# A change to a kernel

A Trainium2 kernel in Tile for eight cores. Each change is traced through the code before it is run; then its result is given, and at the end why.

## The inputs

From the reference program:

~~~python
kernel_name = 'mk_adj_preln_d2_adj_r2_c30c23'
~~~

The reference program's inputs, by name, type and shape, before any split over the cores:

~~~text
x: bfloat16 [8, 1024, 128]
adj: bfloat16 [1024, 1024]
L0_gnn_W: bfloat16 [128, 128]
L0_gnn_b_lin: bfloat16 [128]
L0_gnn_b: bfloat16 [128]
L1_gnn_Wc: bfloat16 [128, 128]
L1_gnn_bc: bfloat16 [128]
L1_gnn_g1: bfloat16 [128]
L1_gnn_be1: bfloat16 [128]
L1_gnn_Wq: bfloat16 [128, 128]
L1_gnn_Wk: bfloat16 [128, 128]
L1_gnn_Wv: bfloat16 [128, 128]
L1_gnn_Wo: bfloat16 [128, 128]
L1_gnn_bo: bfloat16 [128]
L1_gnn_g2: bfloat16 [128]
L1_gnn_be2: bfloat16 [128]
L1_gnn_W1: bfloat16 [128, 256]
L1_gnn_b1: bfloat16 [256]
L1_gnn_W2: bfloat16 [256, 128]
L1_gnn_b2: bfloat16 [128]
L1_gnn_g3: bfloat16 [128]
L1_gnn_be3: bfloat16 [128]
~~~

## The kernel

This version passes the check below.

~~~python
from concourse import bass, mybir
from concourse.masks import make_identity
from concourse.libnrt import ArmIdentity
from concourse.replica_groups import get_dma_mask_from_physical
BF = mybir.dt.bfloat16
F32 = mybir.dt.float32
I32 = mybir.dt.int32
AF = mybir.ActivationFunctionType
ALU = mybir.AluOpType
P = 128
NT = 8
N = 1024
D = 128
H = 4
EPS = 1e-5
L0_SHIFT = 50.0
CHEB_STEPS = 4
RHO = 0.6
WARM = 11
LAG = 6
REP = 32
POOL_MASKS = (16, 18, 20, 23, 25, 27)
CHUNKS = ((0, 4), (4, 2), (6, 2))
def input_shard_spec():
    return {"x": (("core_a", "core_b", "hbm"), None, None)}
def kernel(tc, ins, outs):
    nc = tc.nc
    out = outs[0]
    with (
        tc.tile_pool(name="const", bufs=1) as cp,
        tc.tile_pool(name="work", bufs=2) as wp,
        tc.tile_pool(name="prob", bufs=8) as pp,
        tc.tile_pool(name="small", bufs=4) as sp,
        tc.tile_pool(name="psS", bufs=2, space=bass.MemoryType.PSUM) as psS,
        tc.tile_pool(name="psB", bufs=3, space=bass.MemoryType.PSUM) as psB,
        tc.tile_pool(name="psE", bufs=1, space=bass.MemoryType.PSUM) as psE,
    ):
        def S_ps(dt=F32):
            return psS.tile([P, 1024], dt, name="ps_s", tag="s")
        def S_1(shape, dt=F32):
            return S_ps(dt)[:, 0 : shape[1]]
        def B_ps(shape=(P, 512), dt=F32):
            return psB.tile(list(shape), dt, name="ps_b", tag="b")
        def E_ps(shape=(P, 512), dt=F32):
            return psE.tile(list(shape), dt, name="ps_e", tag="e")
        def const(name, shape, dt=BF):
            return cp.tile(list(shape), dt, name=name)
        x_sb = const("x_sb", [P, NT, D])
        for c, (t0, nb) in enumerate(CHUNKS):
            eng = nc.scalar if c == 0 else nc.sync
            eng.dma_start(out=x_sb[:, t0 : t0 + nb], in_=ins["x"][0, t0 * P : (t0 + nb) * P].rearrange("(p t) d -> p t d", t=nb))
        nc.scalar.preload_act_table_set("natural_log_exp_and_others")
        ident = const("ident", [P, P])
        make_identity(nc, ident[:])
        ones = const("ones", [P, P])
        nc.vector.memset(ones[:], 1.0)
        wide = const("wide", [P, 512])
        nc.vector.memset(wide[:], 0.0)
        ps = E_ps()
        for _ in range(WARM):
            nc.tensor.matmul(ps[:], lhsT=ones[:], rhs=wide[:], start=True, stop=True)
        def keep_warm(ps, n):
            for _ in range(n):
                nc.tensor.matmul(ps[:, 0:512], lhsT=ones[:], rhs=wide[:], start=True, stop=True)
        W0 = const("W0", [P, D])
        nc.sync.dma_start(out=W0[:], in_=ins["L0_gnn_W"][:, :])
        def col(name, key):
            n = ins[key].shape[0] // P
            raw = const(name + "_raw", [P, n])
            nc.sync.dma_start(out=raw[:], in_=ins[key][:].rearrange("(t p) -> p t", p=P))
            t = const(name, [P, n], F32)
            nc.gpsimd.tensor_copy(out=t[:], in_=raw[:])
            return t
        def row(name, key):
            t = const(name, [P, D])
            nc.sync.dma_start(out=t[:], in_=ins[key][:].partition_broadcast(P))
            return t
        A = const("A", [P, NT, N])
        for t in range(NT):
            nc.sync.dma_start(out=A[:, t], in_=ins["adj"][t * P : (t + 1) * P, :])
            if t == 0:
                blin_c = col("blin_c", "L0_gnn_b_lin")
        blin_r = row("blin_r", "L0_gnn_b_lin")
        b_r = row("b_r", "L0_gnn_b")
        wts = {}
        for k in ("Wc", "Wq", "Wk", "Wv", "Wo"):
            wts[k] = const(k, [P, D])
            nc.sync.dma_start(out=wts[k][:], in_=ins["L1_gnn_" + k][:, :])
        bc_r = row("bc_r", "L1_gnn_bc")
        g1c = col("g1c", "L1_gnn_g1")
        be1c = col("be1c", "L1_gnn_be1")
        bo_c = col("bo_c", "L1_gnn_bo")
        g2c = col("g2c", "L1_gnn_g2")
        be2c = col("be2c", "L1_gnn_be2")
        W1 = const("W1", [P, 256])
        nc.sync.dma_start(out=W1[:], in_=ins["L1_gnn_W1"][:, :])
        W2 = const("W2", [P, 2, D])
        nc.sync.dma_start(out=W2[:], in_=ins["L1_gnn_W2"][:, :].rearrange("(t p) d -> p t d", p=P))
        b1c = col("b1c", "L1_gnn_b1")
        b2c = col("b2c", "L1_gnn_b2")
        g3_r = row("g3_r", "L1_gnn_g3")
        be3_r = row("be3_r", "L1_gnn_be3")
        onesf = const("onesf", [P, P], F32)
        nc.vector.memset(onesf[:], 1.0)
        mhalf = const("mhalf", [P, NT], F32)
        nc.vector.memset(mhalf[:], -0.5)
        sh_t = const("sh_t", [P, 1], F32)
        nc.vector.memset(sh_t[:], -L0_SHIFT)
        eps_t = const("eps_t", [P, 1], F32)
        nc.vector.memset(eps_t[:], EPS)
        def rsqrt_newton(r, var, nt, between=()):
            def t(name, dt=F32):
                return sp.tile([P, nt], dt, name=name, tag=f"{name}{nt}")
            ve = t("ve")
            nc.vector.tensor_scalar(out=ve[:], in0=var, scalar1=EPS, scalar2=None, op0=ALU.add)
            half = t("half", I32)
            nc.vector.tensor_scalar(out=half[:], in0=ve[:].bitcast(I32), scalar1=1, scalar2=None, op0=ALU.arith_shift_right)
            guess = t("guess", I32)
            nc.vector.tensor_scalar(out=guess[:], in0=half[:], scalar1=-1.0, scalar2=float(0x5F3759DF), op0=ALU.mult, op1=ALU.add)
            cur = guess[:].bitcast(F32)
            for k in range(3):
                sq = t("sq")
                nc.vector.tensor_tensor(out=sq[:], in0=cur, in1=cur, op=ALU.mult)
                w = t("w")
                nc.vector.scalar_tensor_tensor(out=w[:], in0=sq[:], scalar=-0.5, in1=ve[:], op0=ALU.mult, op1=ALU.mult)
                nxt = r if k == 2 else t("nxt")
                if k < len(between):
                    between[k]()
                nc.vector.scalar_tensor_tensor(out=nxt[:], in0=w[:], scalar=1.5, in1=cur, op0=ALU.add, op1=ALU.mult)
                cur = nxt[:]
        def ln(dst, src, nt, rstd="act", sides=None):
            st = sp.tile([P, nt, 6], F32, name="st", tag=f"st{nt}")
            mv = sp.tile([P, nt, 2], F32, name="mv", tag=f"mv{nt}")
            for t in range(nt):
                nc.vector.bn_stats(out=st[:, t], in_=src(t))
            for t in range(nt):
                nc.vector.bn_aggr(out=mv[:, t], in_=st[:, t])
            r = sp.tile([P, nt], F32, name="r", tag=f"r{nt}")
            if rstd == "act":
                lv = sp.tile([P, nt], F32, name="lv", tag=f"lv{nt}")
                nc.scalar.activation(out=lv[:], in_=mv[:, :, 1], func=AF.Ln, bias=eps_t[:])
                nc.scalar.activation(out=r[:], in_=lv[:], func=AF.Exp, scale=-0.5)
            elif rstd == "newton":
                rsqrt_newton(r, mv[:, :, 1], nt)
            else:
                ve = sp.tile([P, nt], F32, name="ve", tag=f"ve{nt}")
                nc.vector.tensor_scalar(out=ve[:], in0=mv[:, :, 1], scalar1=EPS, scalar2=None, op0=ALU.add)
                nc.gpsimd.tensor_tensor(out=r[:], in0=ve[:], in1=mhalf[:, 0:nt], op=ALU.pow)
            sides = sides or (nc.vector,) * nt
            if nc.scalar in sides:
                nmr = sp.tile([P, nt], F32, name="nmr", tag=f"nmr{nt}")
                nc.vector.scalar_tensor_tensor(out=nmr[:], in0=mv[:, :, 0], scalar=-1.0, in1=r[:], op0=ALU.mult, op1=ALU.mult)
            for t in range(nt):
                if sides[t] is nc.scalar:
                    nc.scalar.activation(out=dst(t), in_=src(t), func=AF.Identity, scale=r[:, t : t + 1], bias=nmr[:, t : t + 1])
                else:
                    sides[t].tensor_scalar(out=dst(t), in0=src(t), scalar1=mv[:, t, 0:1], scalar2=r[:, t : t + 1],
                                           op0=ALU.subtract, op1=ALU.mult)
        def transposes(src, nt):
            ps = S_ps(BF)
            for t in range(nt):
                nc.tensor.transpose(ps[:, t * P : (t + 1) * P], src(t), ident[:])
            return ps[:, 0 : nt * P]
        def relu_to_cols(dst, ps, t0, nb, eng):
            o = dst[:, t0 * P : (t0 + nb) * P].rearrange("d (p t) -> d t p", t=nb)
            i = ps.rearrange("d (t p) -> d t p", t=nb)
            if eng is nc.scalar:
                nc.scalar.activation(out=o, in_=i, func=AF.Relu)
            else:
                nc.vector.tensor_scalar(out=o, in0=i, scalar1=0.0, scalar2=None, op0=ALU.max)
        sched = tc.manual_schedule(engines={mybir.EngineType.PE})
        sched.__enter__()
        xz = const("xz", [P, NT, D])
        xrT = const("xrT", [P, N])
        hT = [const(f"hT{k}", [P, 512]) for k in range(2)]
        V0 = const("V0", [P, NT, 129])
        nc.gpsimd.memset(V0[:, :, 128:129], 1.0)
        AT = const("AT", [P, NT, N])
        S = const("S", [P, NT, N])
        e = const("e", [P, NT])
        E = const("E", [P, NT, P])
        En = const("En", [P, NT, P])
        cs = const("cs", [P, 2], F32)
        mu4 = const("four_mu", [P, 1], F32)
        xb = const("xb", [P, NT, D], F32)
        y = const("y", [P, NT, D], F32)
        def transpose_A(t):
            ps = B_ps((P, N), BF)
            for j in range(NT):
                nc.tensor.transpose(ps[:, j * P : (j + 1) * P], A[:, t, j * P : (j + 1) * P], ident[:])
            src = ps[:].rearrange("p (j i) -> p j i", j=NT)
            dst = AT[:, :, t * P : (t + 1) * P]
            if t in (1, 4):
                nc.scalar.activation(out=dst, in_=src, func=AF.Copy)
            else:
                nc.vector.tensor_copy(out=dst, in_=src)
        def column_sums(t):
            for j in range(NT):
                nc.tensor.matmul(dps[:, 1, j], lhsT=A[:, t, j * P : (j + 1) * P], rhs=ones[:, 0:REP],
                                 start=(t == 0 and j == 0), stop=(t == NT - 1), skip_group_check=True)
        def row_sums(t):
            for j in range(NT):
                nc.tensor.matmul(dps[:, 0, t], lhsT=AT[:, j, t * P : (t + 1) * P], rhs=ones[:, 0:REP],
                                 start=False, stop=(j == NT - 1), skip_group_check=True)
        pes = []
        def l0_scores(m):
            ps = S_ps()
            for hf in range(2):
                nc.tensor.matmul(ps[:, hf * 512 : hf * 512 + 512], lhsT=hT[m // 4][:, (m % 4) * P : (m % 4 + 1) * P],
                                 rhs=hT[hf][:], start=True, stop=True)
            pe = pp.tile([P, N], BF, name="pe", tag="pe")
            nc.scalar.activation(out=pe[:], in_=ps[:], func=AF.Exp, bias=sh_t[:])
            pes.append(pe)
        def colsum(V, w):
            ps = B_ps((P, w))
            for t in range(NT):
                nc.tensor.matmul(ps[:], lhsT=ones[:], rhs=V(t), start=(t == 0), stop=(t == NT - 1))
            return ps
        for t0 in (0, 4):
            ln(lambda t: xz[:, t0 + t], lambda t: x_sb[:, t0 + t], 4,
               sides=(nc.vector, nc.vector, nc.gpsimd, nc.scalar) if t0 == 0 else (nc.vector, nc.gpsimd, nc.vector, nc.scalar))
        dps = E_ps((P, 2, NT, REP))
        def take_A(t):
            transpose_A(t)
            column_sums(t)
        take_A(0)
        take_A(1)
        for k, (t0, nb) in enumerate(CHUNKS):
            relu_to_cols(xrT, transposes(lambda t: xz[:, t0 + t], nb), t0, nb, nc.scalar if k == 1 else nc.vector)
            if k == 0:
                take_A(2)
        take_A(3)
        ps = S_ps()
        for hf in range(2):
            nc.tensor.matmul(ps[:, hf * 512 : hf * 512 + 512], lhsT=W0[:], rhs=xrT[:, hf * 512 : hf * 512 + 512], start=True, stop=True)
        nc.scalar.activation(out=hT[0][:], in_=ps[:, 0:512], func=AF.Identity, bias=blin_c[:])
        nc.vector.tensor_scalar(out=hT[1][:], in0=ps[:, 512:], scalar1=blin_c[:], scalar2=None, op0=ALU.add)
        take_A(4)
        take_A(5)
        l0_scores(0)
        take_A(6)
        l0_scores(1)
        take_A(7)
        l0_scores(2)
        for hf in range(2):
            ps = B_ps()
            for t in range(4):
                nc.tensor.matmul(ps[:, t * P : (t + 1) * P], lhsT=xrT[:, (hf * 4 + t) * P : (hf * 4 + t + 1) * P], rhs=W0[:], start=True, stop=True)
            src = ps[:].rearrange("p (t d) -> p t d", t=4)
            if hf == 0:
                nc.vector.tensor_copy(out=V0[:, 0:4, 0:128], in_=src)
            else:
                nc.scalar.activation(out=V0[:, 4:8, 0:128], in_=src, func=AF.Copy)
        l0_scores(3)
        for t in range(NT):
            row_sums(t)
        vs0 = const("vs0", [P, 129])
        ps = colsum(lambda t: V0[:, t], 129)
        nc.scalar.activation(out=vs0[:], in_=ps[:], func=AF.Copy)
        bb = const("bb", [P, D], F32)
        nc.gpsimd.tensor_tensor(out=bb[:], in0=blin_r[:], in1=b_r[:], op=ALU.add)
        nc.gpsimd.tensor_tensor(out=xb[:], in0=x_sb[:], in1=bb[:].unsqueeze(1).broadcast_to([P, NT, D]), op=ALU.add)
        def matvec(v, M):
            ps = E_ps((P, NT, REP))
            for j in range(NT):
                for i in range(NT):
                    nc.tensor.matmul(ps[:, i], lhsT=M[:, j, i * P : (i + 1) * P], rhs=v[:, j : j + 1].broadcast_to([P, REP]),
                                     start=(j == 0 and i == 0), stop=(j == NT - 1), skip_group_check=True)
                if j == 3:
                    yield
            return ps[:, :, 0]
        def eig():
            with tc.high_priority():
                dsb = sp.tile([P, 2, NT], F32, name="dsb", tag="dsb")
                nc.vector.tensor_copy(out=dsb[:], in_=dps[:, :, :, 0])
                ub = sp.tile([P, NT], BF, name="ub", tag="ub")
                nc.vector.tensor_tensor(out=ub[:], in0=dsb[:, 0], in1=dsb[:, 1], op=ALU.add)
                nc.vector.tensor_scalar(out=e[:], in0=dsb[:, 0], scalar1=0.0, scalar2=None, op0=ALU.is_equal)
            yield
            with tc.high_priority():
                tot = E_ps((P, NT))
                nc.tensor.matmul(tot[:], lhsT=ones[:], rhs=ub[:], start=True, stop=True)
                tr = sp.tile([P, 1], F32, name="tr", tag="tr")
                nc.vector.tensor_reduce(out=tr[:], in_=tot[:], axis=mybir.AxisListType.X, op=ALU.add)
                nc.vector.tensor_scalar(out=tr[:], in0=tr[:], scalar1=RHO / N, scalar2=1e-6, op0=ALU.mult, op1=ALU.max)
                nc.vector.reciprocal(out=cs[:, 0:1], in_=tr[:])
                nc.vector.tensor_scalar(out=cs[:, 1:2], in0=cs[:, 0:1], scalar1=2.0, scalar2=None, op0=ALU.mult)
                v_prev = ones[:, 0:NT]
                v_cur = sp.tile([P, NT], BF, name="vk", tag="vk")
                nc.vector.tensor_scalar(out=v_cur[:], in0=ub[:], scalar1=cs[:, 0:1], scalar2=None, op0=ALU.mult)
            yield
            for k in range(CHEB_STEPS):
                with tc.high_priority():
                    u = yield from matvec(v_cur, S)
                    if k < CHEB_STEPS - 1:
                        v_new = sp.tile([P, NT], BF, name="vk", tag="vk")
                        nc.vector.scalar_tensor_tensor(out=v_new[:], in0=u, scalar=cs[:, 1:2], in1=v_prev, op0=ALU.mult, op1=ALU.subtract)
                        v_prev, v_cur = v_cur[:], v_new
                yield
            with tc.high_priority():
                pr = sp.tile([P, 3, NT], F32, name="pr", tag="pr")
                us = sp.tile([P, NT], F32, name="us", tag="us")
                nc.vector.tensor_copy(out=us[:], in_=u)
                nc.vector.tensor_tensor(out=pr[:, 0], in0=v_cur[:], in1=v_cur[:], op=ALU.mult)
                nc.vector.tensor_tensor(out=pr[:, 1], in0=us[:], in1=v_cur[:], op=ALU.mult)
                nc.vector.tensor_tensor(out=pr[:, 2], in0=us[:], in1=us[:], op=ALU.mult)
                dots = E_ps((P, 3 * NT))
                nc.tensor.matmul(dots[:], lhsT=onesf[:], rhs=pr[:].rearrange("p a b -> p (a b)"), start=True, stop=True)
                dd = const("dd", [P, 3], F32)
                nc.vector.tensor_reduce(out=dd[:], in_=dots[:].rearrange("p (a b) -> p a b", a=3), axis=mybir.AxisListType.X, op=ALU.add)
                mu = const("mu", [P, 2], F32)
                nc.vector.reciprocal(out=mu[:, 0:1], in_=dd[:, 0:1])
                nc.vector.tensor_scalar(out=mu[:, 0:1], in0=mu[:, 0:1], scalar1=dd[:, 1:2], scalar2=2e-8, op0=ALU.mult, op1=ALU.add)
                nc.vector.reciprocal(out=mu[:, 1:2], in_=mu[:, 0:1])
                nc.vector.tensor_scalar(out=mu4[:], in0=mu[:, 1:2], scalar1=4.0, scalar2=None, op0=ALU.mult)
        eg = eig()
        step = lambda: next(eg, None)
        step()
        l0_scores(4)
        step()
        l0_scores(5)
        def nat(t):
            t0, nb = next((a, b) for a, b in CHUNKS if a <= t < a + b)
            return bass.ds(t0 * P + t - t0, P, step=nb)
        av = [B_ps((P, 3 * 129)) for _ in range(3)]
        def av_slice(i):
            return av[i // 3][:, (i % 3) * 129 : (i % 3) * 129 + 129]
        def l0_mask(m):
            pm = pp.tile([P, N], BF, name="pm", tag="pm", bufs=4)
            nc.vector.tensor_tensor(out=pm[:], in0=pes[m][:], in1=AT[:, m], op=ALU.mult)
            return pm
        def l0_av(m, pm):
            for i in range(NT):
                nc.tensor.matmul(av_slice(i), lhsT=pm[:, nat(i)], rhs=V0[:, m],
                                 start=(m == 0 and i % 3 == 0), stop=False, skip_group_check=True)
        def add_S(t, eng):
            eng.tensor_tensor(out=S[:, t], in0=A[:, t], in1=AT[:, t], op=ALU.add)
        add_S(6, nc.gpsimd)
        add_S(7, nc.gpsimd)
        nc.gpsimd.tensor_tensor(out=E[:], in0=ident[:].unsqueeze(1).broadcast_to([P, NT, P]),
                                in1=e[:].unsqueeze(2).broadcast_to([P, NT, P]), op=ALU.mult)
        for t0, nb in CHUNKS:
            nc.gpsimd.tensor_copy(out=En[:, t0 : t0 + nb].rearrange("q t p -> q (t p)").rearrange("q (t p) -> q t p", t=nb),
                                  in_=E[:, t0 : t0 + nb].rearrange("q t p -> q (t p)").rearrange("q (p t) -> q t p", t=nb))
        add_S(0, nc.vector)
        add_S(1, nc.vector)
        pms = [l0_mask(0)]
        add_S(2, nc.vector)
        add_S(3, nc.vector)
        pms.append(l0_mask(1))
        add_S(4, nc.vector)
        add_S(5, nc.vector)
        l0_scores(6)
        l0_scores(7)
        for m in range(NT):
            l0_av(m, pms[m])
            if m + 2 < NT:
                pms.append(l0_mask(m + 2))
            if m in (3, 4):
                step()
        for i in range(NT):
            nc.tensor.matmul(av_slice(i), lhsT=En[:, i], rhs=vs0[:], start=False, stop=True, skip_group_check=True)
        step()
        rs = const("rs", [P, NT], F32)
        yz = const("yz", [P, NT, D])
        hxT = const("hxT", [P, N])
        G = const("G", [P, NT, D])
        Gb = const("Gb", [P, NT, D])
        for k in range(3):
            n = min(3, NT - 3 * k)
            nc.vector.reciprocal(out=rs[:, 3 * k : 3 * k + n],
                                 in_=av[k][:, 0 : n * 129].rearrange("p (t d) -> p t d", d=129)[:, :, 128])
        def y_ln(t0):
            for i in range(t0, t0 + 4):
                nc.vector.scalar_tensor_tensor(out=y[:, i], in0=av_slice(i)[:, 0:128], scalar=rs[:, i : i + 1], in1=xb[:, i],
                                               op0=ALU.mult, op1=ALU.add)
            ln(lambda t: yz[:, t0 + t], lambda t: y[:, t0 + t], 4, sides=(nc.scalar, nc.vector, nc.vector, nc.scalar))
        def y_cols(c):
            t0, nb = CHUNKS[c]
            if c == 0:
                ps = transposes(lambda t: yz[:, t0 + t], nb)
            else:
                ps = B_ps((P, nb * P), BF)
                for t in range(nb):
                    nc.tensor.transpose(ps[:, t * P : (t + 1) * P], yz[:, t0 + t], ident[:])
                ps = ps[:]
            relu_to_cols(hxT, ps, t0, nb, nc.scalar if c != 2 else nc.vector)
        def g_half(hf):
            h4 = slice(hf * 4, hf * 4 + 4)
            ps = S_ps()
            for t in range(4):
                nc.tensor.matmul(ps[:, t * P : (t + 1) * P], lhsT=hxT[:, (hf * 4 + t) * P : (hf * 4 + t + 1) * P], rhs=wts["Wc"][:], start=True, stop=True)
            src = ps[:, 0:512].rearrange("p (t d) -> p t d", t=4)
            if hf == 0:
                nc.scalar.activation(out=G[:, h4], in_=src, func=AF.Copy)
            else:
                nc.vector.tensor_copy(out=G[:, h4], in_=src)
            nc.gpsimd.tensor_tensor(out=Gb[:, h4], in0=G[:, h4], in1=bc_r[:].unsqueeze(1).broadcast_to([P, 4, D]), op=ALU.subtract)
        y_ln(0)
        step()
        step()
        step()
        y_ln(4)
        y_cols(0)
        step()
        g_half(0)
        warm = S_ps()
        keep_warm(warm, 4)
        y_cols(1)
        y_cols(2)
        step()
        keep_warm(warm, 2)
        g_half(1)
        keep_warm(warm, 2)
        for _ in eg:
            pass
        x1T = [const(f"x1T{k}", [P, 512]) for k in range(2)]
        x1b = [const(f"x1b{k}", [P, 512]) for k in range(2)]
        qT = [const(f"qT{k}", [P, 512]) for k in range(2)]
        kT = [const(f"kT{k}", [P, 512]) for k in range(2)]
        V = [const(f"V{k}", [P, 4, H, 33]) for k in range(2)]
        for k in range(2):
            nc.gpsimd.memset(V[k][:, :, :, 32:33], 1.0)
        vsum = const("vsum", [P, H * 33])
        vs_ps = []
        def x1_pre(hf):
            U = B_ps()
            for i in range(4):
                for t in range(NT):
                    nc.tensor.matmul(U[:, i * P : (i + 1) * P], lhsT=AT[:, t, (hf * 4 + i) * P : (hf * 4 + i + 1) * P], rhs=G[:, t],
                                     start=(t == 0), stop=(t == NT - 1))
            h = wp.tile([P, 4, D], F32, name="h", tag="h")
            nc.vector.scalar_tensor_tensor(out=h[:].rearrange("p t d -> p (t d)"), in0=U[:], scalar=mu4[:],
                                           in1=Gb[:, hf * 4 : hf * 4 + 4].rearrange("p t d -> p (t d)"), op0=ALU.mult, op1=ALU.subtract)
            z = wp.tile([P, 4, D], BF, name="z", tag="z")
            ln(lambda t: z[:, t], lambda t: h[:, t], 4, sides=(nc.vector, nc.scalar, nc.vector, nc.scalar) if hf == 0 else (nc.vector, nc.vector, nc.vector, nc.gpsimd))
            return z
        def x1_t(hf, z):
            sl = slice(hf * 512, hf * 512 + 512)
            zt = E_ps((P, 512), BF)
            for t in range(4):
                nc.tensor.transpose(zt[:, t * P : (t + 1) * P], z[:, t], ident[:])
            hr = wp.tile([P, 512], BF, name="hr", tag="hr")
            nc.scalar.activation(out=hr[:], in_=zt[:], func=AF.Relu, scale=g1c[:], bias=be1c[:])
            nc.vector.tensor_tensor(out=x1T[hf][:], in0=hr[:], in1=hxT[:, sl], op=ALU.add)
            nc.gpsimd.tensor_scalar(out=x1b[hf][:], in0=x1T[hf][:], scalar1=bo_c[:], scalar2=None, op0=ALU.add)
        def x1_qk(hf):
            ps = B_ps()
            nc.tensor.matmul(ps[:], lhsT=wts["Wk"][:], rhs=x1T[hf][:], start=True, stop=True)
            nc.scalar.activation(out=kT[hf][:], in_=ps[:], func=AF.Copy)
            ps = E_ps()
            nc.tensor.matmul(ps[:], lhsT=wts["Wq"][:], rhs=x1T[hf][:], start=True, stop=True)
            nc.vector.tensor_copy(out=qT[hf][:], in_=ps[:])
        def x1_v(hf):
            ps = B_ps()
            for t in range(4):
                nc.tensor.matmul(ps[:, t * P : (t + 1) * P], lhsT=x1T[hf][:, t * P : (t + 1) * P], rhs=wts["Wv"][:], start=True, stop=True)
            nc.vector.tensor_copy(out=V[hf][:, :, :, 0:32], in_=ps[:].rearrange("p (t h d) -> p t h d", t=4, h=H))
        scale = 1.0 / (32.0 ** 0.5)
        yb = const("yb", [P, NT, D], F32)
        every = [const(f"every{c}", [P, 8, nb * D]) for c, (_, nb) in enumerate(CHUNKS)]
        fin = [const(f"fin{c}", [P, nb * D]) for c, (_, nb) in enumerate(CHUNKS)]
        accs = {}
        groups = [(c, m0, g) for c, (t0, nb) in enumerate(CHUNKS) for m0 in range(0, NT, 4 // nb) for g in range(2)]
        def cols(tiles, t0, nb):
            return tiles[t0 // 4][:, (t0 % 4) * P : (t0 % 4 + nb) * P]
        def scores(i):
            c, m0, g = groups[i]
            t0, nb = CHUNKS[c]
            w, mg = nb * P, 4 // nb
            ps = S_ps()
            for k in range(mg):
                m = m0 + k
                for h in (2 * g, 2 * g + 1):
                    o = (h % 2) * 512 + k * w
                    nc.tensor.matmul(ps[:, o : o + w], lhsT=kT[m // 4][32 * h : 32 * h + 32, (m % 4) * P : (m % 4 + 1) * P],
                                     rhs=cols(qT, t0, nb)[32 * h : 32 * h + 32], start=True, stop=True)
            pe = pp.tile([P, 1024], BF, name="pe", tag="pe")
            nc.scalar.activation(out=pe[:], in_=ps[:], func=AF.Exp, scale=scale)
            pm = pp.tile([P, 2, mg, w], BF, name="pm1", tag="pm1", bufs=9)
            eng = nc.gpsimd if i in POOL_MASKS else nc.vector
            with tc.high_priority():
                eng.tensor_tensor(out=pm[:], in0=pe[:].rearrange("p (h k n) -> p h k n", h=2, k=mg),
                                  in1=AT[:, m0 : m0 + mg, t0 * P : t0 * P + w].unsqueeze(1).broadcast_to([P, 2, mg, w]), op=ALU.mult)
            return pm
        def weigh(i, pm):
            c, m0, g = groups[i]
            t0, nb = CHUNKS[c]
            mg = 4 // nb
            if m0 == 0 and g == 0:
                accs[c] = [B_ps((P, 2, H, 33)) for _ in range(nb // 2)]
            acc = accs[c]
            for k in range(mg):
                for h in (2 * g, 2 * g + 1):
                    for b in range(nb):
                        nc.tensor.matmul(acc[b // 2][:, b % 2, h], lhsT=pm[:, h % 2, k, b * P : (b + 1) * P], rhs=V[(m0 + k) // 4][:, (m0 + k) % 4, h],
                                         start=(m0 + k + g + h == 0 and b % 2 == 0), stop=False, skip_group_check=True)
            if m0 + mg == NT and g == 1:
                for b in range(nb):
                    nc.tensor.matmul(acc[b // 2][:, b % 2].rearrange("p h d -> p (h d)"), lhsT=E[:, t0 + b], rhs=vsum[:],
                                     start=False, stop=True, skip_group_check=True)
        x2b = [const(f"x2b{c}", [P, nb * P]) for c, (_, nb) in enumerate(CHUNKS)]
        x2T = [const(f"x2T{c}", [P, nb * P]) for c, (_, nb) in enumerate(CHUNKS)]
        def ffn_in(c):
            t0, nb = CHUNKS[c]
            w = nb * P
            acc = accs[c]
            on = wp.tile([P, nb, H, 32], BF, name="on", tag=f"on{nb}")
            for k, a in enumerate(acc):
                rec = sp.tile([P, 2, H], F32, name="rec", tag="rec")
                nc.vector.reciprocal(out=rec[:], in_=a[:, :, :, 32])
                nc.vector.tensor_tensor(out=on[:, 2 * k : 2 * k + 2], in0=a[:, :, :, 0:32],
                                        in1=rec[:].unsqueeze(3).broadcast_to([P, 2, H, 32]), op=ALU.mult)
            yield 2
            alloc = B_ps if c else E_ps
            ot = alloc((P, w), BF)
            for t in range(nb):
                nc.tensor.transpose(ot[:, t * P : (t + 1) * P], on[:, t].rearrange("p h d -> p (h d)"), ident[:])
            onT = wp.tile([P, w], BF, name="onT", tag=f"onT{nb}")
            nc.vector.tensor_copy(out=onT[:], in_=ot[:])
            yield 2
            ps = alloc((P, w))
            for t in range(nb):
                nc.tensor.matmul(ps[:, t * P : (t + 1) * P], lhsT=cols(x1b, t0 + t, 1), rhs=ident[:], start=(t == 0), stop=False,
                                 skip_group_check=True)
            for t in range(nb):
                nc.tensor.matmul(ps[:, t * P : (t + 1) * P], lhsT=onT[:, t * P : (t + 1) * P], rhs=wts["Wo"][:], start=False, stop=True,
                                 skip_group_check=True)
            z = wp.tile([P, nb, D], BF, name="z2", tag=f"z2{nb}")
            if c < 1:
                ln(lambda t: z[:, t], lambda t: ps[:, t * P : (t + 1) * P], nb)
            else:
                st = sp.tile([P, nb, 6], F32, name="st", tag=f"st{nb}")
                mv = sp.tile([P, nb, 2], F32, name="mv", tag=f"mv{nb}")
                for t in range(nb):
                    nc.vector.bn_stats(out=st[:, t], in_=ps[:, t * P : (t + 1) * P])
                for t in range(nb):
                    nc.vector.bn_aggr(out=mv[:, t], in_=st[:, t])
                ve = sp.tile([P, nb], F32, name="ve", tag=f"ve{nb}")
                nc.vector.tensor_scalar(out=ve[:], in0=mv[:, :, 1], scalar1=EPS, scalar2=None, op0=ALU.add)
                r = sp.tile([P, nb], F32, name="r", tag=f"r{nb}")
                nc.gpsimd.tensor_tensor(out=r[:], in0=ve[:], in1=mhalf[:, 0:nb], op=ALU.pow)
                yield 99
                for t in range(nb):
                    nc.vector.tensor_scalar(out=z[:, t], in0=ps[:, t * P : (t + 1) * P], scalar1=mv[:, t, 0:1], scalar2=r[:, t : t + 1],
                                            op0=ALU.subtract, op1=ALU.mult)
            yield 99
            zt = (B_ps if c == 2 else E_ps)((P, w), BF)
            for t in range(nb):
                nc.tensor.transpose(zt[:, t * P : (t + 1) * P], z[:, t], ident[:])
            nc.vector.tensor_scalar(out=x2T[c][:], in0=zt[:], scalar1=g2c[:], scalar2=be2c[:], op0=ALU.mult, op1=ALU.add)
            nc.gpsimd.tensor_scalar(out=x2b[c][:], in0=x2T[c][:], scalar1=b2c[:], scalar2=None, op0=ALU.add)
        gls = [const(f"gl{c}", [P, 2, nb * P]) for c, (_, nb) in enumerate(CHUNKS)]
        up = {}
        down = {}
        st3, r3, nm3, z3s = {}, {}, {}, {}
        def up_mm(c):
            w = CHUNKS[c][1] * P
            up[c] = ps = S_ps()
            for j in range(2):
                nc.tensor.matmul(ps[:, j * 512 : j * 512 + w], lhsT=W1[:, j * P : (j + 1) * P], rhs=x2T[c][:], start=True, stop=True)
        def gelu(c):
            w = CHUNKS[c][1] * P
            for j in range(2):
                nc.scalar.activation(out=gls[c][:, j], in_=up[c][:, j * 512 : j * 512 + w], func=AF.Gelu, bias=b1c[:, j : j + 1])
        def down_pre(c, alloc):
            nb = CHUNKS[c][1]
            down[c] = ps = alloc((P, nb * P))
            for t in range(nb):
                nc.tensor.matmul(ps[:, t * P : (t + 1) * P], lhsT=x2b[c][:, bass.ds(t, P, step=nb)], rhs=ident[:], start=(t == 0), stop=False,
                                 skip_group_check=True)
        def down_mm(c):
            nb = CHUNKS[c][1]
            for j in range(2):
                for t in range(nb):
                    nc.tensor.matmul(down[c][:, t * P : (t + 1) * P], lhsT=gls[c][:, j, bass.ds(t, P, step=nb)], rhs=W2[:, j],
                                     start=False, stop=(j == 1), skip_group_check=True)
        def ln3_stats(c):
            nb = CHUNKS[c][1]
            st = sp.tile([P, nb, 6], F32, name="st", tag=f"st{nb}")
            mv = sp.tile([P, nb, 2], F32, name="mv", tag=f"mv3{c}", bufs=1)
            for t in range(nb):
                nc.vector.bn_stats(out=st[:, t], in_=down[c][:, t * P : (t + 1) * P])
            for t in range(nb):
                nc.vector.bn_aggr(out=mv[:, t], in_=st[:, t])
            st3[c] = mv
        def ln3_rstd(c, between=()):
            nb = CHUNKS[c][1]
            r3[c] = r = sp.tile([P, nb], F32, name="r", tag=f"r3{c}", bufs=1)
            if c == 2:
                rsqrt_newton(r, st3[c][:, :, 1], nb, between)
            else:
                ve = sp.tile([P, nb], F32, name="ve", tag=f"ve{nb}")
                nc.vector.tensor_scalar(out=ve[:], in0=st3[c][:, :, 1], scalar1=EPS, scalar2=None, op0=ALU.add)
                nc.gpsimd.tensor_tensor(out=r[:], in0=ve[:], in1=mhalf[:, 0:nb], op=ALU.pow)
        def ln3_shift(c):
            nb = CHUNKS[c][1]
            nm3[c] = sp.tile([P, nb], F32, name="nmr", tag=f"nmr3{c}", bufs=1)
            nc.vector.scalar_tensor_tensor(out=nm3[c][:], in0=st3[c][:, :, 0], scalar=-1.0, in1=r3[c][:], op0=ALU.mult, op1=ALU.mult)
        def ln3_apply(c):
            nb = CHUNKS[c][1]
            z3s[c] = z3 = wp.tile([P, nb, D], BF, name="z3", tag=f"z3{c}", bufs=1)
            for t in range(nb):
                src = down[c][:, t * P : (t + 1) * P]
                if c != 1:
                    nc.vector.tensor_scalar(out=z3[:, t], in0=src, scalar1=st3[c][:, t, 0:1], scalar2=r3[c][:, t : t + 1],
                                            op0=ALU.subtract, op1=ALU.mult)
                else:
                    nc.scalar.activation(out=z3[:, t], in_=src, func=AF.Identity, scale=r3[c][:, t : t + 1], bias=nm3[c][:, t : t + 1])
        zgs = {}
        def scale_out(c):
            t0, nb = CHUNKS[c]
            zgs[c] = zg = wp.tile([P, nb, D], BF, name="zg", tag=f"zg{c}", bufs=1)
            nc.vector.tensor_tensor(out=zg[:], in0=z3s[c][:], in1=g3_r[:].unsqueeze(1).broadcast_to([P, nb, D]), op=ALU.mult)
        def add_residual(c):
            t0, nb = CHUNKS[c]
            nc.vector.tensor_tensor(out=fin[c][:].rearrange("p (t d) -> p t d", t=nb), in0=zgs[c][:], in1=yb[:, t0 : t0 + nb], op=ALU.add)
        z0 = x1_pre(0)
        z1 = x1_pre(1)
        x1_t(0, z0)
        x1_qk(0)
        pms = {}
        queue = []
        def advance():
            for item in list(queue):
                item[1] -= 1
                if item[1] <= 0:
                    item[1] = next(item[0], None)
                    if item[1] is None:
                        queue.remove(item)
        nc.gpsimd.tensor_tensor(out=yb[:], in0=y[:], in1=be3_r[:].unsqueeze(1).broadcast_to([P, NT, D]), op=ALU.add)
        n = len(groups)
        for i in range(n + LAG):
            if i == n:
                sched.__exit__(None, None, None)
                sched = tc.manual_schedule(engines={mybir.EngineType.PE, mybir.EngineType.Activation, mybir.EngineType.DVE, mybir.EngineType.Pool})
                sched.__enter__()
            if i < n:
                if i == 2:
                    x1_t(1, z1)
                    x1_v(0)
                if i == 5:
                    x1_qk(1)
                if i == 6:
                    x1_v(1)
                if i == 8:
                    ps = E_ps((P, H * 33))
                    for t in range(NT):
                        nc.tensor.matmul(ps[:], lhsT=ones[:], rhs=V[t // 4][:, t % 4].rearrange("p h d -> p (h d)"), start=(t == 0), stop=(t == NT - 1))
                    nc.vector.tensor_copy(out=vsum[:], in_=ps[:])
                pms[i] = scores(i)
            if i >= LAG:
                k = i - LAG
                weigh(k, pms.pop(k))
                c, m0, g = groups[k]
                if k + 1 == n or groups[k + 1][0] != c:
                    if c == 0:
                        tail0 = ffn_in(0)
                        queue.append([tail0, 1])
                    if c == 1:
                        tail1 = ffn_in(1)
            advance()
            if i in (n - 1, n + 1, n + 3):
                next(tail1)
        last = ffn_in(2)
        for _ in tail0:
            pass
        next(last)
        up_mm(0)
        gelu(0)
        next(tail1, None)
        next(last)
        for _ in tail1:
            pass
        next(last)
        up_mm(1)
        gelu(1)
        down_pre(0, E_ps)
        down_mm(0)
        down_pre(1, S_1)
        down_mm(1)
        next(last)
        ln3_stats(0)
        ln3_rstd(0)
        for _ in last:
            pass
        up_mm(2)
        gelu(2)
        down_pre(2, B_ps)
        down_mm(2)
        ln3_stats(1)
        ln3_rstd(1)
        ln3_apply(0)
        scale_out(0)
        add_residual(0)
        ln3_shift(1)
        ln3_apply(1)
        ln3_stats(2)
        ln3_rstd(2, [lambda: scale_out(1), lambda: add_residual(1)])
        ln3_apply(2)
        scale_out(2)
        add_residual(2)
        sched.__exit__(None, None, None)
        phys = {ArmIdentity(k, n=128).logical: k for k in range(128)}
        with tc.collective(replica_groups=[list(range(8))], shared_outs=[t[:] for t in every], sems=3) as cc:
            for arm in tc.SwitchCoreId([mybir.EngineType.Pool, mybir.EngineType.SP], n=128):
                rank = arm.logical % 8
                dst = ArmIdentity(phys[arm.logical - rank], n=128)
                peers = [phys[arm.logical - rank + k] for k in range(8)]
                landed = sum(get_dma_mask_from_physical(k, dst.pa.phys).bit_count() for k in peers[1:])
                if rank == 0:
                    cc.wait_entry_barrier(synchronizes=[])
                for c, (t0, nb) in enumerate(CHUNKS):
                    rows = slice(t0 * P, (t0 + nb) * P)
                    if rank == 0:
                        nc.sync.dma_start(out=out[0, rows].rearrange("(p t) d -> p (t d)", t=nb), in_=fin[c][:])
                        cc.wait_inc(cc.sems[c], landed, acquire=[every[c][:]])
                        nc.sync.dma_start(out=out[1:8, rows].rearrange("r (p t) d -> p r (t d)", t=nb), in_=every[c][:, 1:8])
                    else:
                        cc.remote_dma(every[c][:, rank], fin[c][:], remote_sem=cc.sems[c], pid=dst.pa.pnc, routing_id=dst.pa.rid,
                                      dma_engine_mask=get_dma_mask_from_physical(arm.pa.phys, dst.pa.phys))
~~~

## The check

Each version is built for the chip and then run in the instruction-level simulator with its race detector on. The run must end, and the outputs must be finite and agree with the reference within bounds. A version can fail by a data race, a semaphore race, a deadlock, NaN or inf, wrong values, a read of memory that it has not written, or a refusal by the build. The simulator fills memory that was never written with NaN and refuses most reads of bytes that still belong to an earlier tile. Tile gives a tile its slot at its first write; tiles of one tag take their slots in the order in which the code first writes them, while other ready work may be reordered; a deadlock over slots is found when the kernel is built. The race detector takes semaphore waits and drains, with what follows from them, as order. Queue order serves between TensorE's matmuls and transposes, except in the row-tile case below; on another engine it does not order a compute instruction's write after an earlier compute instruction's read, whatever the distance. It also counts as data races, when nothing orders them, two engines on one PSUM bank and 32-partition quadrant, reads included; two matmuls from different row tiles of one tiling mode into one bank and quadrant; and two Pool instructions in which different Q7 cores both read or both write the same 16 partitions, the cores being counted from each operand's start partition. A wait on an engine's compute instruction covers its earlier compute instructions. Most reads of SBUF or PSUM bytes last written under another tensor's name are refused, padding included.

## Change 1, to the kernel above

~~~diff
--- before.py
+++ after.py
@@ -660,32 +660,33 @@
                     if c == 1:
                         tail1 = ffn_in(1)
             advance()
-            if i in (n - 1, n + 1, n + 3):
-                next(tail1)
         last = ffn_in(2)
+        next(tail1)
+        next(last)
+        next(tail1)
         for _ in tail0:
             pass
-        next(last)
         up_mm(0)
         gelu(0)
-        next(tail1, None)
         next(last)
+        next(tail1)
+        next(last)
+        down_pre(0, E_ps)
+        next(tail1)
+        next(last)
+        down_mm(0)
         for _ in tail1:
             pass
-        next(last)
+        for _ in last:
+            pass
         up_mm(1)
         gelu(1)
-        down_pre(0, E_ps)
-        down_mm(0)
-        down_pre(1, S_1)
-        down_mm(1)
-        next(last)
+        up_mm(2)
+        gelu(2)
         ln3_stats(0)
         ln3_rstd(0)
-        for _ in last:
-            pass
-        up_mm(2)
-        gelu(2)
+        down_pre(1, B_ps)
+        down_mm(1)
         down_pre(2, B_ps)
         down_mm(2)
         ln3_stats(1)
~~~

### Trace

1. The diff, in order.
 - Loop tail: the calls `next(tail1)` at i = n-1, n+1, n+3 go. No tile is named; PSUM tag "b" is read later.
 - After the loop: `tail1` and `last` alternate (tags "b", "e"), around `tail0`, `up_mm(0)` and `gelu(0)` (tag "s").
 - `down_pre(0, E_ps)` moves up, before the end of `tail1`; `down_mm(0)` follows one step of each generator later.
 - `up_mm(1)`, `gelu(1)`, `up_mm(2)`, `gelu(2)` become adjacent (tag "s").
 - `down_pre(1, S_1)` becomes `down_pre(1, B_ps)`, and it and `down_mm(1)` move behind `ln3_rstd(0)`.

2. Generator steps. `ffn_in(0)` yields after `on`, after `onT`, after `z`, then ends with `zt`. `ffn_in(1)` and `ffn_in(2)` yield after `on`, `onT`, the Pool `pow`, and `z`, then end with `zt`. The groups number 16 + 8 + 8, so n = 32. `tail0` is created at i = 21 and advances at 21, 23 and 25, then sits on 99. `tail1` is created at i = 29 and now has taken no step when the loop ends at i = 37.

3. Does the delay of `tail1` starve tag "b" (3 slots) inside the loop? `accs[0]` takes two slots and is released by the first step of `tail0` at i = 21. `accs[1]`, one tile, is first written at i = 22, `accs[2]`, one tile, at i = 30. Two slots are in use at most after i = 21, so one is free.

4. Tag "b" after the loop. `next(tail1)` reads `accs[1]`, `next(last)` reads `accs[2]`: both slots free up. `ot` of chunk 1, then `ot` of chunk 2, each is copied into `onT` at once. Then `ps` of chunk 1 and `ps` of chunk 2 hold two slots until their `z` writes, which come in the fourth `next` of each. Three slots suffice here.

5. Tag "e" has `bufs=1`. Its users after the loop, in code order:
 - `zt` of `tail0` (c = 0), read by the `x2T[0]` write and free after it;
 - `down[0]`, from `down_pre(0, E_ps)`;
 - `zt` of `tail1`: `zt = (B_ps if c == 2 else E_ps)((P, w), BF)`, with c = 1 choosing `E_ps`.
 The suspicion: is `down[0]` dead when that `zt` is first written?

6. Counting the steps of `tail1`: first `on`, second `onT`, third `pow` (all before `down_pre(0, E_ps)`), fourth `z` (just after it). `for _ in tail1` after `down_mm(0)` therefore runs `zt`, its two transposes, and the `x2T[1]` and `x2b[1]` writes. In the earlier version `tail1` was exhausted before `down_pre(0, E_ps)`, so the tile order there was `zt` first.

7. Readers of `down[0]`: `ln3_stats(0)` reads it with `bn_stats`, and `ln3_apply(0)` reads it with `tensor_scalar` (c != 1, VectorE). Both stand later in code than `for _ in tail1`; `ln3_apply(0)` stands after `ln3_rstd(1)`. So the sole "e" slot cannot be released until that apply.

8. Could reordering rescue it? From i == n, `tc.manual_schedule` lists PE, Activation, DVE and Pool, so each keeps code order until `sched.__exit__` after `add_residual(2)`. On VectorE the `x2T[1]` write, which reads `zt`, precedes `ln3_apply(0)`. The transposes into `zt` wait for the slot, the `x2T[1]` write waits for the transposes, and the apply waits behind that write. On PE, `up_mm(1)` and `down_mm(1)` also stand behind the transposes, and `ln3_stats(1)` ahead of the apply needs `down_mm(1)`. The cycle is closed, with no other "e" slot to take.

9. Remaining places. Tag "s" has two slots: `up[0]` is read by `gelu(0)`, `up[1]` takes the other, and `up[2]` reuses the first after `gelu(0)`; nothing waits backwards. Tag "b" late: `zt` of `last` is freed by `x2T[2]`, after which `down[1]` and `down[2]` take two slots. `down_pre(0)` reads `x2b[0]`, written on Pool at the end of `tail0`, before its use. The shape (P, 256) fp32 for `down[1]` fits one 2 KiB bank.

10. Weighing: tags "b" and "s" hold, and operands stay legal. The "e" tag has one slot, asked for by `zt` of chunk 1 while `down[0]` still has readers queued behind it on VectorE. That holds on every schedule, since the order is fixed, and it is met when the kernel is built, before any value is computed. The forecast is a deadlock over the slot.

Verdict before the run: it deadlocks (chance of passing: 3 in 100).

### Result

The version deadlocked.

~~~text
concourse.bass_interp.DeadlockException: Deadlock detected!
Tile ps_e_1898 (needed by I-1899, InstMatmult from kernel.py::550) is waiting for a slot of tag 'e' of pool 'psE' (bufs=1); all of that tag's slots are held by ps_e_1881.
If the tiles on a line above must be live at the same time, raise bufs= for their tag or give some of them another tag.
Core 0, ins I-1900, InstMatmult from kernel.py::550 deadlocked waiting for instruction I-1899, InstMatmult from kernel.py::550 to start in instruction I-1900
Core 0, ins I-1901, InstTensorScalarPtr from kernel.py::551 deadlocked waiting for instruction I-1900, InstMatmult from kernel.py::550 to complete in instruction I-1901
Core 0, ins I-1901, InstTensorScalarPtr from kernel.py::551 deadlocked waiting for instruction I-1899, InstMatmult from kernel.py::550 to complete in instruction I-1901
Core 0, ins I-1902, InstTensorScalarPtr from kernel.py::552 deadlocked waiting for instruction I-1901, InstTensorScalarPtr from kernel.py::551 to complete in instruction I-1902
Core 0, ins I-1904, InstMatmult from kernel.py::550 deadlocked waiting for instruction I-1900, InstMatmult from kernel.py::550 to start in instruction I-1904
Core 0, ins I-1906, InstTensorScalarPtr from kernel.py::551 deadlocked waiting for instruction I-1901, InstTensorScalarPtr from kernel.py::551 to start in instruction I-1906
Core 0, ins I-1907, InstTensorScalarPtr from kernels/tile_own_6e27ab04ae
~~~

## Trying a fix

Steps 5 to 8 found it: `ps_e_1898` is chunk 1's `zt`, and `ps_e_1881` is `down[0]`. The repair must free `zt` of tag 'e' (bufs=1). Selecting `B_ps` for it keeps the new order and the early `down_pre(0, E_ps)`.

~~~diff
--- before.py
+++ after.py
@@ -546,5 +546,5 @@
                                             op0=ALU.subtract, op1=ALU.mult)
             yield 99
-            zt = (B_ps if c == 2 else E_ps)((P, w), BF)
+            zt = (B_ps if c else E_ps)((P, w), BF)
             for t in range(nb):
                 nc.tensor.transpose(zt[:, t * P : (t + 1) * P], z[:, t], ident[:])
~~~

Chunk 1's `zt` now follows both chunks' `ps` tiles in tag "b"; both `z` writes stand earlier in code, so their slots come free. The `zt` tiles of chunks 1 and 2 are read by the `x2T` writes before `down[1]` and `down[2]` need two slots of three. Tag "e" keeps only `down[0]`. A second fault hidden by the build stop remains possible, but operands, shapes and arithmetic stay unchanged, so passing is likely. Chance of passing: 93 in 100.

The patched version passed the check.

The run confirms that the patched version passes the check; it was not run on a chip. The patch cures the fault and keeps every move of the change; the price is one more tile on tag "b". "Tag "e" keeps only `down[0]`" leaves out chunk 0's `zt`, used earlier. "The repair must free `zt`" is too strong: `down_pre(0, E_ps)` and `down_mm(0)` after `for _ in tail1` would also break the cycle, untested.

## Why change 1 failed

With `bufs=1`, the first write of the next tile of a tag waits for the last reader of the tile before it, so that reader must not itself wait for that write, through data or through the fixed order of an engine. Here it does: `ln3_apply(0)`, the last reader of `down[0]`, stands on VectorE behind the `x2T[1]` write, which needs the transposes into chunk 1's `zt`. The single slot comes from the code and the message, the fixed order from `tc.manual_schedule`. The passing kernel has the same `E_ps` lines; there `tail1` was exhausted before `down_pre(0, E_ps)`, so `zt` had already been read.

On a chip. The build stops while the instructions are being ordered, so no program exists and nothing reaches a chip.

The trace in hindsight. The forecast of a deadlock was right, and by the real cause; steps 5 to 8 decided it. The recount agrees: n = 32, `tail0` stepped at 21, 23 and 25, `tail1` created at 29, its fourth step just after `down_pre(0, E_ps)`. The message settles the suspicion raised in step 5. The patched version bears out that tags "b" and "s" hold, as steps 4 and 9 argued, even with chunk 1's `zt` added to "b".

To carry over. When an allocation is moved ahead of a generator's remaining steps under a fixed engine order, list every user of its PSUM tag in the new code order. With `bufs=1`, it is safe against this deadlock if the earlier tile's last reader, and all that it waits for, come in the code before the next tile's first write. A reader that comes later on another engine closes a cycle only if it waits for that write; follow those waits before judging.
